# A change to a kernel

A Trainium2 kernel in raw Bass. Each change is traced through the code before it is run; then its result is given, and at the end why.

## The inputs

The reference program's inputs, by name, type and shape:

~~~text
x: float32 [32, 56, 128]
ctx_1024: float32 [32, 1500, 128]
mask_BxS2_bk0: bool [32, 1500]
L0_attn_in_proj_w: float32 [512, 128]
L0_attn_A_log: float32 [256, 16]
L0_attn_B_mat: float32 [256, 16]
L0_attn_C_mat: float32 [256, 16]
L0_attn_out_proj_w: float32 [128, 256]
L0_attn_ln_w: float32 [128]
L0_attn_ln_b: float32 [128]
L0_xattn_ln_x_g: float32 [128]
L0_xattn_ln_x_b: float32 [128]
L0_xattn_ln_l_g: float32 [128]
L0_xattn_ln_l_b: float32 [128]
L0_xattn_q_gamma: float32 [64]
L0_xattn_k_gamma: float32 [64]
L0_xattn_W_q: float32 [128, 128]
L0_xattn_W_kv: float32 [128, 256]
L0_xattn_W_out: float32 [128, 128]
L0_xattn_b_out: float32 [128]
L0_ffn_router_w: float32 [8, 128]
L0_ffn_w1: float32 [128, 1024]
L0_ffn_w2: float32 [1024, 128]
L1_attn_norm_scale: float32 [128]
L1_attn_in_proj_w: float32 [128, 512]
L1_attn_in_proj_b: float32 [512]
L1_attn_out_proj_w: float32 [256, 128]
L1_attn_out_proj_b: float32 [128]
L1_attn_dt_in_w: float32 [256, 64]
L1_attn_dt_in_b: float32 [64]
L1_attn_dt_out_w: float32 [64, 256]
L1_attn_dt_out_b: float32 [256]
L1_attn_b_proj_w: float32 [256, 16]
L1_attn_b_proj_b: float32 [16]
L1_attn_c_proj_w: float32 [256, 16]
L1_attn_c_proj_b: float32 [16]
L1_attn_conv_kernel: float32 [4, 256]
L1_attn_conv_bias: float32 [256]
L1_attn_a_log: float32 [256, 16]
L1_attn_d: float32 [256]
L1_attn_dt_bias: float32 [256]
L1_xattn_Wq: float32 [128, 128]
L1_xattn_bq: float32 [128]
L1_xattn_Wkv: float32 [128, 256]
L1_xattn_bkv: float32 [256]
L1_xattn_Wp: float32 [128, 128]
L1_xattn_bp: float32 [128]
L1_ffn_gate_weight: float32 [8, 128]
L1_ffn_e_score_correction_bias: float32 [8]
L1_ffn_gate_proj: float32 [8, 64, 128]
L1_ffn_up_proj: float32 [8, 64, 128]
L1_ffn_down_proj: float32 [8, 128, 64]
~~~

## The kernel

This version passes the check below. Parts that the changes do not touch are left out, as marked.

~~~python
from contextlib import ExitStack, contextmanager
import numpy as np
import concourse.bass as bass
from concourse import mybir
ALU = mybir.AluOpType
ACT = mybir.ActivationFunctionType
F32 = mybir.dt.float32
BF16 = mybir.dt.bfloat16
U8 = mybir.dt.uint8
AX = mybir.AxisListType.X
RMAX = bass.bass_isa.ReduceOp.max
P = 128
B, L, D = 32, 56, 128
T = B * L
T2 = 2 * L
NT = T // T2
NC = 4
CH = T // NC
BC = B // NC
TPC = NT // NC
INNER = 256
DS = 16
S2 = 1500
KP = 125
KT = S2 // KP
NX = 4
E = 8
# ... lines 28 to 30 left out
class Counted:
    def __init__(self, sem):
        self.sem, self.base = sem, 0
    def __call__(self, count):
        return self.base + count
def wait_apart(eng, sem, count, spare):
    eng.wait_ge(sem, count)
    eng.sem_inc(spare)
class Core:
    def __init__(self, nc, dram, out, ctx):
        self.nc, self.dram, self.out, self.ctx = nc, dram, out, ctx
        self.counted = {}
        self.apart = self.sem("apart")
    def sb(self, name, shape, dt=F32):
        return self.ctx.enter_context(self.nc.sbuf_tensor(name, shape, dt))
    def sem(self, name):
        return self.ctx.enter_context(self.nc.semaphore(name))
# ... lines 48 to 52 left out
def scope(core, stage):
    with ExitStack() as ctx:
        def sb(name, shape, dt=F32):
            return ctx.enter_context(core.nc.sbuf_tensor(f"{stage}_{name}", shape, dt))
        def psum(name, shape, dt=F32):
            return ctx.enter_context(core.nc.psum_tensor(f"{stage}_{name}", shape, dt))
        yield sb, psum
# ... lines 60 to 64 left out
def stage_constants(core):
    nc = core.nc
    core.ident = core.sb("ident", [P, P])
    core.ones = core.sb("ones", [P, P])
    core.eps_ln = core.sb("eps_ln", [P, 1])
    core.eps_rms = core.sb("eps_rms", [P, 1])
    core.selector = core.sb("selector", [96, 32, P], BF16)
    core.x_tm = core.sb("x_tm", [T2, NT, D])
    core.xT = core.sb("xT", [D, T])
    zeroed, loaded = core.sem("const_zeroed"), core.sem("const_loaded")
    with nc.Block() as block:
        @block.gpsimd
        def _(pool):
            pool.memset(core.ident[:, :], 0.0).then_inc(zeroed, 1)
            pool.memset(core.ones[:, :], 1.0)
            pool.memset(core.eps_ln[:, :], LN_EPS)
            pool.memset(core.eps_rms[:, :], 1e-6)
            pool.wait_ge(zeroed, 1)
            pool.affine_select(out=core.ident[:, :], in_=core.ident[:, :], compare_op=ALU.not_equal,
                               fill=1.0, base=0, pattern=[[-1, P]], channel_multiplier=1)
        @block.sync
        def _(sp):
            sp.dma_start(core.x_tm[:, :, :], core.dram["x"].rearrange("b t d -> (b t) d")
                         .rearrange("(n p) d -> p n d", p=T2)).then_inc(loaded, 16)
            sp.wait_ge(loaded, 16)
def stage_norm(core, name, project=None, factor=1.0, rms=False, gain=None, shift=None,
# ... lines 91 to 93 left out
    roots, scales, normed, turned, kept = (core.shared(s) for s in ("n_roots", "n_scales", "n_normed", "n_turned", "n_kept"))
    squared = core.shared("n_squared")
    with scope(core, name) as (sb, psum):
# ... lines 97 to 99 left out
        keep = core.x_tm if residual else sb("keep", [T2, NT, D])
# ... lines 101 to 105 left out
        with nc.Block() as block:
            @block.tensor
            def _(pe):
                for c in range(NC + 2):
# ... lines 110 to 114 left out
                    if c >= 2 and outT:
# ... lines 116 to 119 left out
                        last.then_inc(turned.sem, 1)
            @block.vector
            def _(ve):
# ... lines 123 to 142 left out
                def scale_and_offset(c):
                    tiles = slice(c * TPC, (c + 1) * TPC)
# ... lines 145 to 149 left out
                def take(c):
                    ve.wait_ge(turned.sem, turned(c + 1))
                    if gain is None:
                        ve.tensor_copy(outT(c)[0], outT(c)[1](xt[:, c, 0:CH]))
                    elif shift is None:
                        ve.tensor_scalar(outT(c)[0], outT(c)[1](xt[:, c, 0:CH]), gain, None, ALU.mult)
                    else:
                        ve.tensor_scalar(outT(c)[0], outT(c)[1](xt[:, c, 0:CH]), gain, shift, ALU.mult, ALU.add)
                for c in range(NC + 3):
                    if c < NC:
                        statistics(c)
                    if 1 <= c < NC + 1:
                        scale_and_offset(c - 1)
                    if c >= 3 and outT:
                        take(c - 3)
            @block.scalar
            def _(act):
                eps = core.eps_rms if rms else core.eps_ln
                for c in range(NC + 1):
                    if c < NC:
                        tiles = slice(c * TPC, (c + 1) * TPC)
                        if rms:
                            act.wait_ge(squared.sem, squared(2 * c + 2))
                        else:
                            act.wait_ge(moments.sem, moments(c + 1))
                        act.activation(std[:, tiles], mv[:, tiles, 1], ACT.Sqrt, bias=eps[0:T2, :]).then_inc(roots.sem, 1)
                    if c:
                        act.wait_ge(scales.sem, scales(2 * c))
                        for n in range((c - 1) * TPC, c * TPC):
                            last = act.activation(keep[:, n, :], z[:, n, :], ACT.Identity,
                                                  bias=offset[:, n:n + 1], scale=rstd[:, n:n + 1])
                        last.then_inc(normed.sem, 1)
            if final:
                @block.sync
                def _(sp):
                    rows = core.out.rearrange("b t d -> (b t) d").rearrange("(n p) d -> p n d", p=T2)
                    for c in range(NC):
                        tiles = slice(c * TPC, (c + 1) * TPC)
                        sp.wait_ge(normed.sem, normed(c + 1))
                        sp.dma_start(rows[:, tiles, :], keep[:, tiles, :]).then_inc(kept.sem, 16)
                    sp.wait_ge(kept.sem, kept(16 * NC))
        projected.base += NC if project else 0
        added.base += NC if project else 0
        stats.base += NC
        moments.base += NC
        squared.base += 2 * NC if rms else 0
        roots.base += NC
        scales.base += 2 * NC
        normed.base += NC
# ... lines 199 to 222 stand in the diff
        c_gp = sb2("c_gp", [NG, 2, P])
        cA = sb2("cA", [P, 2, NG])
        mine = sb2("mine", [P, CPG])
        a_col = sb2("a_col", [P, 1])
        with nc.Block() as block:
            @block.sync
            def _(sp):
                sp.dma_start(win[:, :], d["L0_attn_in_proj_wT"]).then_inc(loads, 16)
                sp.dma_start(lnw[:, :], d["L0_attn_ln"]).then_inc(loads, 16)
# ... lines 232 to 247 stand in the diff
                    pool.memset(mine[:, :], 1.0).then_inc(built, 1)
                    pool.memset(cexp[:, :, :], 0.0).then_inc(built, 1)
                    pool.wait_ge(built, 1)
                    pool.affine_select(out=mine[:, :], in_=mine[:, :], compare_op=ALU.is_ge, fill=0.0,
                                       base=0, pattern=[[-DS, CPG]], channel_multiplier=1).then_inc(built, 1)
                    pool.wait_ge(built, 3)
                    pool.affine_select(out=mine[:, :], in_=mine[:, :], compare_op=ALU.is_ge, fill=0.0,
# ... lines 255 to 284 stand in the diff
                        ve.tensor_tensor(eb[:, h, :, :, :].rearrange("p j i s -> p (j i) s"),
                                         over(spread[:, :].unsqueeze(2), [P, RB, DS]),
                                         over(bcol[:, h, :].unsqueeze(1), [P, RB, DS]), ALU.mult)
                    ve.wait_ge(got, 2)
                    ve.tensor_scalar(cA[:, 1, :], cA[:, 1, :], -0.01, -10.0, ALU.min, ALU.max).then_inc(got, 1)
# ... lines 290 to 352 stand in the diff
                        at = (g % (RB // CPG)) * CPG
                        last = pool.tensor_scalar(cexp[:, g, at:at + CPG], mine[:, :], cA[:, 0, g:g + 1], None, ALU.mult)
                    last.then_inc(made_cexp, 1)
                    pool.memset(selector[:, :, :], 0.0).then_inc(made_selector, 1)
                    for part in range(3):
                        pool.wait_ge(made_selector, 1 + part)
                        pool.affine_select(out=selector[:, :, :], in_=selector[:, :, :], compare_op=ALU.not_equal,
                                           fill=1.0, base=-32 * part, pattern=[[-1, 32], [0, P]],
# ... lines 361 to 455 stand in the diff
VW = DH + 1
HINV = 1.0 / D
def stage_attention(core):
    nc, d = core.nc, core.dram
    with scope(core, "b") as (sb, psum):
        mk = sb("mk", [D, D])
        mv_ext = sb("mv_ext", [D, HB, VW])
        qw = sb("qw", [D, B, QR])
        qblk = sb("qblk", [P, B, HB, L])
        klT = sb("klT", [P, T])
        vl = sb("vl", [L, B, HB, VW])
        aT = sb("aT", [HB * DH, T])
        wout = sb("wout", [HB * DH, D])
        bout = sb("bout", [T2, D])
        negmask = sb("negmask", [B, S2], BF16)
        onehot = sb("onehot", [B, B, QR], BF16)
        xc = sb("xc", [KP, NX, KT, D])
        loads = [core.sem(f"b_load{x}") for x in range(NX)]
        stage_latents(core, mk, mv_ext, qw, qblk, klT, vl, wout, bout, negmask, onehot, xc, loads)
        with scope(core, "bm") as (sb2, _):
            att = sb2("att", [P, B, DH])
            with scope(core, "bl") as (sb3, psum3):
                stage_context(core, sb3, psum3, mk, mv_ext, qw, qblk, klT, vl, att, negmask, onehot, xc, loads)
            heads_to_features(core, "bh", att, aT, None, bout)
        def project(pe, n, out):
            return pe.matmul(out, aT[:, n * T2:(n + 1) * T2], wout[:, :], start=True, stop=True)
        stage_norm(core, "bn", project=project, outT=by_batch(core.xT))
def context_in(core):
    return core.dram["ctx_1024"].rearrange("b (p k) f -> b p k f", k=KT)
def stage_latents(core, mk, mv_ext, qw, qblk, klT, vl, wout, bout, negmask, onehot, xc, ctx_loads):
    nc, d = core.nc, core.dram
    with scope(core, "bq") as (sb, psum):
        w = sb("w", [D, 3, D])
        lng = sb("lng", [D, 4])
        gam = sb("gam", [L, 2, DH])
        lT = sb("lT", [D, T])
        mask8 = sb("mask8", [B, S2], U8)
        loads = core.sem("bq_loads")
        with nc.Block() as block:
            @block.sync
            def _(sp):
# ... lines 497 to 501 left out
                sp.dma_start(wout[:, :], d["L0_xattn_W_out"]).then_inc(loads, 16)
# ... lines 503 to 506 left out
            def _(ve):
                ve.memset(qblk[:, :, :, :], 0.0)
                ve.memset(vl[:, :, :, DH:VW], 1.0)
                ve.memset(mv_ext[:, :, DH:VW], HINV)
                ve.tensor_copy(onehot[:, :, :], over(core.ident[0:B, 0:B].unsqueeze(2), [B, B, QR]))
                ve.wait_ge(loads, 8 * 16)
                ve.tensor_scalar(negmask[:, :], mask8[:, :], 1.0, -NEG, ALU.subtract, ALU.mult)
        stage_norm(core, "bln", residual=False, gain=lng[:, 2:3], shift=lng[:, 3:4], outT=by_batch(lT))
        with scope(core, "bw") as (sb2, psum2):
# ... lines 516 to 523 left out
            qT = sb2("qT", [P, T])
            ps = psum2("ps", [P, 8, 512])
            g = {s: core.sem(f"bw_{s}") for s in ("fold", "mean", "m", "qkv", "taken", "sq", "sq_last", "ss", "root", "inv", "unit",
                                                  "turned", "copied", "wide", "kept", "mkt", "mktc")}
            with nc.Block() as block:
                @block.sync
                def _(sp):
                    for n in range(NX):
                        sp.dma_start(xc[:, n, :, :], context_in(core)[n]).then_inc(ctx_loads[n], 16)
                @block.tensor
                def _(pe):
# ... lines 535 to 538 left out
                    for c in range(NC + 2):
# ... lines 540 to 545 left out
                        if c == 0:
                            pe.wait_ge(g["m"], 2)
                            pe.transpose(ps[:, 5, 0:D], mk[:, :], core.ident[:, :]).then_inc(g["mkt"], 1)
                        if c >= 2:
                            done = c - 2
                            pe.wait_ge(g["unit"], 2 * done + 3)
                            for which in range(2):
# ... lines 553 to 558 left out
                                last.then_inc(g["turned"], 1)
# ... lines 560 to 569 left out
                def _(pool):
                    pool.memset(mkT[:, :, :], 0.0).then_inc(g["mktc"], 1)
                    for c in range(NC - 1):
                        of = slice(c * BC, (c + 1) * BC)
                        pool.wait_ge(g["taken"], 2 * (c + 1) * BC)
                        pool.tensor_tensor(sq[:, of, :, :], qk[:, of, :, :], qk[:, of, :, :], ALU.mult).then_inc(g["sq"], 1)
                @block.scalar
                def _(act):
                    def root(c):
                        of = slice(c * BC, (c + 1) * BC)
                        act.wait_ge(g["ss"], c + 1)
                        act.activation(inv[:, of, :], ss[:, of, :], ACT.Sqrt, scale=1.0 / DH).then_inc(g["root"], 1)
                    for b in range(B):
                        act.wait_ge(g["qkv"], b + 1)
                        act.activation(qk[:, b, :, :], ps[0:L, 1 + b % 4, 0:2 * D].rearrange("p (k d) -> p k d", d=DH),
                                       ACT.Copy).then_inc(g["taken"], 1)
                        act.activation(vl[:, b, :, 0:DH], ps[0:L, 1 + b % 4, 2 * D:3 * D].rearrange("p (h d) -> p h d", d=DH),
                                       ACT.Copy).then_inc(g["taken"], 1)
                        if b == BC - 1:
                            act.wait_ge(g["mkt"], 1)
                            act.wait_ge(g["mktc"], 1)
                            for h in range(HB):
                                rows = slice(h * DH, (h + 1) * DH)
                                act.activation(mkT[rows, h, :], ps[rows, 5, 0:D], ACT.Copy).then_inc(g["mktc"], 1)
# ... lines 594 to 599 left out
                    for n in range(HB * NC):
                        c, h = n // HB, n % HB
                        act.wait_ge(g["wide"], n + 1)
                        act.activation(qw[:, c * BC:(c + 1) * BC, h * L:(h + 1) * L],
                                       ps[:, 1 + n % 4, 0:CH].rearrange("p (b t) -> p b t", t=L), ACT.Copy).then_inc(g["kept"], 1)
                @block.vector
                def _(ve):
# ... lines 607 to 616 left out
                    def sums(c):
                        of = slice(c * BC, (c + 1) * BC)
                        if c < NC - 1:
                            ve.wait_ge(g["sq"], c + 1)
                        else:
                            ve.wait_ge(g["sq_last"], 1)
                        ve.tensor_reduce(ss[:, of, :], sq[:, of, :, :], AX, ALU.add).then_inc(g["ss"], 1)
                    def unit(c):
                        of = slice(c * BC, (c + 1) * BC)
                        ve.wait_ge(g["root"], c + 1)
                        ve.tensor_scalar(inv[:, of, :], inv[:, of, :], 1e-8, None, ALU.max).then_inc(g["inv"], 1)
                        ve.wait_ge(g["inv"], 2 * c + 1)
                        ve.reciprocal(inv[:, of, :], inv[:, of, :]).then_inc(g["inv"], 1)
# ... lines 630 to 635 left out
                    def keep(c):
                        ve.wait_ge(g["turned"], 2 * c + 1)
                        src = ps[:, 6, 0:CH]
                        ve.tensor_copy(qT[:, c * CH:(c + 1) * CH], src)
                        for h in range(HB):
                            rows = slice(h * DH, (h + 1) * DH)
# ... lines 642 to 644 left out
                        ve.wait_ge(g["turned"], 2 * c + 2)
# ... lines 646 to 654 left out
def stage_context(core, sb, psum, mk, mv_ext, qw, qblk, klT, vl, att, negmask, onehot, xc, ctx_loads):
# ... lines 656 to 658 left out
    KS = KT // SUB
# ... lines 660 to 685 left out
    def run(eng, step, steps=STEPS):
# ... lines 687 to 701 left out
    with nc.Block() as block:
        @block.sync
        def _(sp):
            def load(n, k):
                sp.wait_ge(s["mix"], n - NX + 1)
                sp.dma_start(xc[:, k % NX, :, :], ctx_dram[bass.ds(n, 1)].rearrange("a p k f -> p (a k) f")
                             if not isinstance(n, int) else ctx_dram[n]).then_inc(ctx_loads[k % NX], 16)
            with sp.Fori(0, (B - NX) // NX) as i:
                for j in range(NX):
                    load(i * NX + (NX + j), j)
        @block.gpsimd
        def _(pool):
# ... lines 714 to 720 left out
            def step(n, k):
# ... lines 722 to 727 left out
                if a_part(k):
                    wait_apart(pool, s["shift"], 2 * n + 2, core.apart)
# ... lines 730 to 733 left out
                if b_part(k):
# ... lines 735 to 737 left out
                    wait_apart(pool, s["top"], n, core.apart)
# ... lines 739 to 741 left out
        def _(ve):
# ... lines 743 to 747 left out
            def step(n, k):
# ... lines 749 to 758 left out
                if a_part(k):
                    wait_apart(ve, s["stats"], n + 1, core.apart)
# ... lines 761 to 763 left out
                if d_part(k):
                    ve.wait_ge(s["rden"], n - 2)
                    for h in range(HB):
                        rows = slice(h * DH, h * DH + L)
# ... lines 768 to 806 left out
        def _(act):
            load_tables(nc, act, LN_EXP_TABLES)
            def roots(n, buf):
# ... lines 810 to 812 left out
                act.activation(rstd[:, buf, :], rstd[:, buf, :], ACT.Exp, scale=-0.5).then_inc(s["rstd"], 1)
            def step(n, k):
                if a_part(k) and k == 0:
                    act.wait_ge(s["const"], 7)
                if b_part(k):
                    buf = (k - 1) % 2
                    act.activation(kl[:, buf, :], klT[:, bass.ds((n - 1) * L, L)], ACT.Copy).then_inc(s["kl"], 1)
                    for u in range(SUB + 1):
                        if u < SUB:
                            act.wait_ge(s["turned"], n * SUB - SUB + u + 1)
                            act.activation(xcT[:, buf, u * KS * KP:(u + 1) * KS * KP], pX[:, (k - 1 + u) % 2, 0:KS * KP],
                                           ACT.Copy).then_inc(s["xcT"], 1)
# ... lines 825 to 835 left out
                if a_part(k):
                    wait_apart(act, s["shift"], 2 * n + 2, core.apart)
# ... lines 838 to 844 left out
                if b_part(k):
                    act.wait_ge(s["floor"], n)
                    act.activation(inv[:, buf, :, :], ss[:, buf, :, :], ACT.Ln, scale=1.0 / DH).then_inc(s["lninv"], 1)
                    act.wait_ge(s["lninv"], n)
                    act.activation(inv[:, buf, :, :], inv[:, buf, :, :], ACT.Exp, scale=-0.5).then_inc(s["inv"], 1)
                if c_part(k):
# ... lines 851 to 855 left out
                    act.activation(mixT[:, :].rearrange("p (h q) -> p h q", h=HB)[:, :, 0:L],
                                   pO[:, mix_at].rearrange("p (h q) -> p h q", h=HB), ACT.Copy).then_inc(s["mixT"], 1)
            run(act, step)
        @block.tensor
        def _(pe):
# ... lines 861 to 866 left out
            def step(n, k):
                if b_part(k):
# ... lines 869 to 872 left out
                    def turn(u):
# ... lines 874 to 878 left out
                        last.then_inc(s["turned"], 1)
                    def keys(u):
# ... lines 881 to 883 left out
                        for r in range(KS):
                            at = slice((u * KS + r) * KP, (u * KS + r + 1) * KP)
# ... lines 886 to 927 left out
def rank_below(ve, s, values, earlier, lots, rank, n, limit, out):
    shape = [T2, NT, n, n]
    other, own = over(values.unsqueeze(2), shape), over(values.unsqueeze(3), shape)
    ve.tensor_tensor(lots[0], other, own, ALU.is_gt).then_inc(s.sem, 1)
# ... lines 932 to 942 left out
def stage_router(core, name, weights_T, bias, groups, parts, beside):
    nc = core.nc
    with scope(core, name) as (sb, psum):
# ... lines 946 to 959 left out
        loads, built, logits, probs, cut, turned = (core.sem(f"{name}_{x}") for x in ("loads", "built", "logits", "probs", "cut", "turned"))
        chain = core.shared("router_chain")
        with nc.Block() as block:
            @block.sync
            def _(sp):
                sp.dma_start(wr[:, :], weights_T).then_inc(loads, 16)
                if bias is not None:
                    sp.dma_start(bias_row[:, :], bias.partition_broadcast(T2)).then_inc(loads, 16)
                beside["sync"](sp)
            @block.gpsimd
            def _(pool):
                pool.memset(earlier[:, :, :], 1.0).then_inc(built, 1)
                pool.wait_ge(built, 1)
                pool.affine_select(out=earlier[:, :, :], in_=earlier[:, :, :], compare_op=ALU.is_ge, fill=0.0,
                                   base=-1, pattern=[[1, E], [-1, E]], channel_multiplier=0).then_inc(built, 1)
# ... lines 975 to 992 left out
            def _(act):
                act.wait_ge(logits, 1)
                act.activation(prob[:, :, :], ps[0:T2, 4, 0:NT * E].rearrange("p (n e) -> p n e", e=E),
                               ACT.Sigmoid).then_inc(probs, 1)
                beside["scalar"](act)
                for c in range(NC):
                    act.wait_ge(turned, c + 1)
                    act.activation(parts[:, c * CH:(c + 1) * CH], ps[0:96, c, 0:CH], ACT.Copy)
# ... lines 1001 to 1048 left out
def stage_experts0(core):
    nc, d = core.nc, core.dram
    with scope(core, "f0") as (sb, psum):
# ... lines 1052 to 1056 left out
        loads, up, rects, wide, weighted = (core.sem(f"f0_{x}") for x in ("loads", "up", "rects", "wide", "weighted"))
# ... lines 1058 to 1088 left out
            def _(pe):
                for n in range(NC * E):
                    c, e, _ = unit(n)
                    if n >= 4:
                        pe.wait_ge(weighted, n - 3)
                    pe.matmul(pw[:, n % 4, 0:CH], core.selector[:, e, :], parts[:, c * CH:(c + 1) * CH], start=True,
                              stop=True).then_inc(wide, 1)
            @block.vector
            def _(ve):
                for n in range(NC * E):
                    ve.wait_ge(wide, n + 1)
                    ve.tensor_tensor(unit(n)[2], unit(n)[2], pw[:, n % 4, 0:CH], ALU.mult).then_inc(weighted, 1)
        def project(pe, n, out):
            for e in range(E):
                last = pe.matmul(out, hidden[:, e, n * T2:(n + 1) * T2], w2[:, e, :], start=(e == 0), stop=(e == E - 1))
            return last
        stage_norm(core, "f0n", project=project, outT=None)
def stage_experts1(core):
    nc, d = core.nc, core.dram
    PR = E // 2
    half = P // 2
    def both(r):
        return core.selector[:, :, :].rearrange("k r m -> k (r m)")[:, r * P + half:(r + 1) * P + half]
    with scope(core, "f1") as (sb, psum):
# ... lines 1113 to 1117 left out
        gate = sb("gate", [P, 2, CH])
        pg = psum("pg", [P, 2, 512])
        pu = psum("pu", [P, 1, 512])
        loads, gates, ups, opened, taken, mixed, wide, weighted = (
            core.sem(f"f1_{x}") for x in ("loads", "gates", "ups", "opened", "taken", "mixed", "wide", "weighted"))
# ... lines 1123 to 1158 left out
            def _(pe):
                for n in range(NC * PR):
                    c, e, _ = unit(n)
                    if n >= 4:
                        pe.wait_ge(weighted, n - 3)
                    pe.matmul(pw[:, n % 4, 0:CH], both(2 * e), parts[:, c * CH:(c + 1) * CH], start=True,
                              stop=True).then_inc(wide, 1)
            @block.vector
            def _(ve):
                for n in range(NC * PR):
                    ve.wait_ge(wide, n + 1)
                    ve.tensor_tensor(unit(n)[2], unit(n)[2], pw[:, n % 4, 0:CH], ALU.mult).then_inc(weighted, 1)
        def project(pe, n, out):
            for e in range(PR):
                last = pe.matmul(out, hidden[:, e, n * T2:(n + 1) * T2], wd[:, e, :], start=(e == 0), stop=(e == PR - 1))
            return last
        stage_norm(core, "f1n", project=project, final=True)
def stage_mamba(core):
# ... lines 1177 to 1179 left out
    with scope(core, "m") as (sb, psum):
# ... lines 1181 to 1186 left out
        wout = sb("wout", [P, H2, D])
        bout = sb("bout", [T2, D])
        BIAS_U, BIAS_Z, CONV_B, DT_B, DT_B2, SKIP, TAP = 0, 1, 2, 3, 4, 5, 6
        with scope(core, "mi") as (sb2, _):
            xnT = sb2("xnT", [D, T])
            scale = sb2("scale", [D, 1])
            win = sb2("win", [D, 2 * INNER])
# ... lines 1194 to 1201 left out
                def _(ve):
                    ve.memset(wbc[:, :, :], 0.0)
# ... lines 1204 to 1216 left out
            with nc.Block() as block:
                @block.sync
                def _(sp):
                    for p in range(3):
                        for k, w in enumerate(("b", "c")):
                            at = slice(32 * p + DS * k, 32 * p + DS * (k + 1))
                            sp.dma_start(wbc[:, :, at], d[f"L1_attn_{w}_proj_w"].rearrange("(h p) s -> p h s", p=P)).then_inc(loads, 16)
                            sp.dma_start(bcb[at, :], d[f"L1_attn_{w}_proj_b"].rearrange("(p a) -> p a", a=1)).then_inc(loads, 16)
                    sp.wait_ge(loads, 21 * 16)
# ... lines 1226 to 1242 left out
            with scope(core, "mip") as (_, psum2), nc.Block() as block:
                ps = psum2("ps", [P, 8, 512])
                @block.gpsimd
                def _(pool):
                    pool.tensor_scalar(bout[:, :], bout[:, :], 0.5, None, ALU.mult).then_inc(s["bias"], 1)
                    pool.wait_ge(s["bias"], 1)
                    pool.tensor_tensor(core.x_tm[:, :, :], core.x_tm[:, :, :], over(bout[:, :].unsqueeze(1), [T2, NT, D]),
                                       ALU.add)
# ... lines 1251 to 1276 left out
                def _(act):
# ... lines 1278 to 1301 left out
                    for h in range(H2):
                        act.wait_ge(s["low_e"], h + 1)
                        for m, (scale_of, _, out) in enumerate(quadratics):
                            act.activation(out[:, h, :], e1[:, h, :], ACT.Square, bias=roots[:, m:m + 1],
                                           scale=scale_of).then_inc(s["squares"], 1)
# ... lines 1307 to 1359 left out
        gT = sb("gT", [P, H2, T])
# ... lines 1361 to 1486 left out
        def project(pe, n, out):
            for h in range(H2):
                last = pe.matmul(out, gT[:, h, n * T2:(n + 1) * T2], wout[:, h, :], start=(h == 0), stop=(h == H2 - 1))
            return last
# ... lines 1491 to 1502 left out
LP = 64
# ... lines 1504 to 1509 left out
        def _(pe):
            for b in range(B):
                g, r = b // 4, b % 4
                if g >= 2 and r == 0:
                    pe.wait_ge(took.sem, took(2 * (g - 1)))
                last = pe.transpose(ps[0:64, g % 2, r * P:(r + 1) * P], att[:, b, :], core.ident[:, :])
                if r == 3:
                    last.then_inc(moved.sem, 1)
        @block.gpsimd
        def _(pool):
            pool.tensor_tensor(core.x_tm[:, :, :], core.x_tm[:, :, :], over(out_bias[:, :].unsqueeze(1), [T2, NT, D]), ALU.add)
# ... lines 1521 to 1555 left out
            loads, built, pre, got = (core.sem(f"cl_{x}") for x in ("loads", "built", "pre", "got"))
# ... lines 1557 to 1559 left out
                def _(sp):
                    for dst, src in ((wqkv[:, 0, :], d["L1_xattn_Wq"]), (wqkv[:, 1:3, :], d["L1_xattn_Wkv"].rearrange("i (k o) -> i k o", k=2)),
                                     (bqk[:, :], d["L1_xattn_bqk"]), (cT[:, :], d["ctx_headT"]),
                                     (wp[:, :], d["L1_xattn_Wp_split"]), (bv[:, :], d["L1_xattn_bv_split"]),
                                     (bp[:, :], d["L1_xattn_bp"].partition_broadcast(T2))):
                        sp.dma_start(dst, src).then_inc(loads, 16)
                    sp.wait_ge(loads, 7 * 16)
# ... lines 1567 to 1721 left out
        def project(pe, n, out):
            return pe.matmul(out, aT[:, n * T2:(n + 1) * T2], wp[:, :], start=True, stop=True)
# ... lines 1724 to 1726 left out
        core = Core(nc, dram, out, ctx)
# ... lines 1728 to 1763 left out
    inputs = {k: np.asarray(v) for k, v in inputs.items()}
# ... lines 1765 to 1775 left out
~~~

## The check

Each version is built for the chip and then run in the instruction-level simulator with its race detector on. The run must end, and the outputs must be finite and agree with the reference within bounds. A version can fail by a data race, a semaphore race, a deadlock, NaN or inf, wrong values, a read of memory that it has not written, or a refusal by the build. The simulator fills memory that was never written with NaN and refuses most reads of bytes that still belong to an earlier tile. The race detector takes semaphore waits and drains, with what follows from them, as order. Queue order serves between TensorE's matmuls and transposes, except in the row-tile case below; on another engine it does not order a compute instruction's write after an earlier compute instruction's read, whatever the distance. It also counts as data races, when nothing orders them, two engines on one PSUM bank and 32-partition quadrant, reads included; two matmuls from different row tiles of one tiling mode into one bank and quadrant; and two Pool instructions in which different Q7 cores both read or both write the same 16 partitions, the cores being counted from each operand's start partition. A wait on an engine's compute instruction covers its earlier compute instructions. Most reads of SBUF or PSUM bytes last written under another tensor's name are refused, padding included.

## Change 1, to the kernel above

~~~diff
--- before.py
+++ after.py
@@ -199,24 +199,32 @@
         turned.base += NC if outT else 0
 def by_batch(xT):
     return lambda c: (xT[:, c * CH:(c + 1) * CH], lambda ap: ap)
-GB = 4
-NB = INNER * DS // P // GB
+NG = INNER * DS // P
+CPG = P // DS
+RB = 32
+TC = 4
+NCH = L // TC
+RC = 3
+W = NG * B
+def pair_of_chunks(c):
+    other = NCH - 1 - c
+    return slice(c, other + 1, other - c) if c < other else slice(c, other - 1 if other else None, other - c)
 def stage_scan(core):
     nc, d = core.nc, core.dram
-    NG = INNER * DS // P
-    CPG = P // DS
     with scope(core, "l0s") as (sb, psum):
         xnT = sb("xnT", [D, L, B])
-        yT = sb("yT", [P, 2, L, B])
+        gT = sb("gT", [P, 2, T])
+        wout = sb("wout", [P, 2, D])
         win = sb("win", [D, 2 * INNER])
         lnw = sb("lnw", [D, 2])
         loads, loads2 = core.sem("l0s_loads"), core.sem("l0r_loads")
         scan_scope = ExitStack()
         sb2, _ = scan_scope.enter_context(scope(core, "l0r"))
-        u = sb2("u", [P, 2, L, 2, GB * B])
-        RB = 32
+        u = sb2("u", [P, RC, TC, 2, W])
+        yT = sb2("yT", [P, 2, NCH, TC * B])
+        gate = sb2("gate", [P, 2, NCH, TC * B])
         xs = sb2("xs", [P, 2, L, B])
-        eb = sb2("eb", [P, 2, 4, CPG, DS])
+        eb = sb2("eb", [P, 2, RB // CPG, CPG, DS])
         cexp = sb2("cexp", [P, NG, RB])
         bcol = sb2("bcol", [P, 2, DS])
         spread = sb2("spread", [P, RB])
@@ -232,16 +240,20 @@
                 sp.dma_start(bcol[:, :, :], d["L0_attn_B_mat"].rearrange("(h p) s -> p h s", p=P)).then_inc(loads2, 16)
                 sp.dma_start(c_gp[:, 0, :], d["L0_attn_C_mat"].rearrange("(g i) s -> g (i s)", i=CPG)).then_inc(loads2, 16)
                 sp.dma_start(c_gp[:, 1, :], d["L0_attn_A_log"].rearrange("(g i) s -> g (i s)", i=CPG)).then_inc(loads2, 16)
+                sp.dma_start(wout[:, :, :], d["L0_attn_out_proj_wT"].rearrange("(h p) d -> p h d", p=P)).then_inc(loads2, 16)
                 sp.wait_ge(loads, 32)
         stage_norm(core, "l0n", residual=False, gain=lnw[:, 0:1], shift=lnw[:, 1:2],
                    outT=lambda c: (xnT[:, :, c * BC:(c + 1) * BC].rearrange("p t b -> p b t"),
                                    lambda ap: ap.rearrange("p (b t) -> p b t", t=L)))
         with scan_scope, scope(core, "l0rp") as (_, psum2):
             pu = psum2("pu", [P, 4, 512])
-            py = psum2("py", [P, 4, 512])
-            built, turned, got, spreads, x_made = (core.sem(f"l0r_{s}") for s in ("built", "turned", "got", "spreads", "x_made"))
-            step_done, u_made, filled_outer, filled_middle = (core.sem(f"l0r_{s}") for s in ("step", "u_made", "outer", "middle"))
-            y_read, y_taken = (core.sem(f"l0r_{s}") for s in ("y_read", "y_taken"))
+            py = psum2("py", [P, 2, 512])
+            pg = psum2("pg", [P, 2, 512])
+            built, turned, got, spreads = (core.sem(f"l0r_{s}") for s in ("built", "turned", "got", "spreads"))
+            made_selector, made_cexp = core.sem("l0r_selector"), core.sem("l0r_cexp")
+            step_done, u_made, filled = (core.sem(f"l0r_{s}") for s in ("step", "u_made", "filled"))
+            y_made, y_taken, y_gated = (core.sem(f"l0r_{s}") for s in ("y_made", "y_taken", "y_gated"))
+            x_made, x_kept = core.sem("l0r_x_made"), core.sem("l0r_x_kept")
             with nc.Block() as block:
                 @block.gpsimd
                 def _(pool):
@@ -255,30 +267,18 @@
                                        base=DS - 1, pattern=[[DS, CPG]], channel_multiplier=-1).then_inc(built, 1)
                 @block.tensor
                 def _(pe):
-                    pe.wait_ge(loads2, 48)
+                    pe.wait_ge(loads2, 64)
                     for k in range(2):
                         pe.transpose(pu[:, 0, k * NG:(k + 1) * NG], c_gp[:, k, :], core.ident[0:NG, 0:NG]).then_inc(turned, 1)
-                    for h in range(2):
-                        for c in range(NC):
-                            bank = py[:, c, 0:CH] if h == 0 else pu[:, c, 0:CH]
-                            if h and c == 0:
-                                pe.wait_ge(got, 2)
-                            pe.matmul(bank, win[:, h * P:(h + 1) * P], xnT[:, c * 14:(c + 1) * 14, :],
-                                      start=True, stop=True).then_inc(x_made, 1)
                 @block.scalar
                 def _(act):
                     act.wait_ge(turned, 2)
-                    act.activation(cA[:, 0, :], pu[:, 0, 0:NG], ACT.Copy).then_inc(got, 1)
+                    act.activation(cA[:, 0, :], pu[:, 0, 0:NG], ACT.Copy, scale=0.5).then_inc(got, 1)
                     act.activation(cA[:, 1, :], pu[:, 0, NG:2 * NG], ACT.Exp).then_inc(got, 1)
-                    for k in range(2 * NC):
-                        h, c = k // NC, k % NC
-                        act.wait_ge(x_made, k + 1)
-                        bank = py[:, c, 0:CH] if h == 0 else pu[:, c, 0:CH]
-                        act.activation(xs[:, h, c * 14:(c + 1) * 14, :], bank.rearrange("p (t b) -> p t b", b=B), ACT.Copy)
                 @block.vector
                 def _(ve):
-                    ve.wait_ge(loads2, 48)
-                    ve.tensor_reduce(spread[:, :], core.ident[:, :].rearrange("p (q c) -> p c q", q=4), AX,
+                    ve.wait_ge(loads2, 64)
+                    ve.tensor_reduce(spread[:, :], core.ident[:, :].rearrange("p (q c) -> p c q", q=P // RB), AX,
                                      ALU.add).then_inc(spreads, 1)
                     ve.wait_ge(spreads, 1)
                     for h in range(2):
@@ -290,63 +290,80 @@
                     ve.wait_ge(got, 3)
                     ve.tensor_reduce(a_col[:, :], cA[:, 1, :], AX, ALU.min, negate=True)
             selector = core.selector
-            made_selector, made_cexp = core.sem("l0r_selector"), core.sem("l0r_cexp")
-            per_block = 2 * 2 * (L - 1) + 2
-            QT = L // NC
-            middle, outer = (1, 2), (0, 3)
-            filled = {middle: filled_middle, outer: filled_outer}
-            copies = 2 * 2 * GB
-            def fill_order(k):
-                return (outer, middle) if k == 0 else (middle, outer)
-            read_of = [(filled[quarters], k * copies + 2 * (i + 1))
-                       for k in range(NB) for quarters in fill_order(k) for i in range(2 * GB)]
-            def scanned(k, step):
-                return k * per_block + 2 + 4 * step
-            def half_done(k):
-                return k % (NB // 2) == NB // 2 - 1
-            def group(k, gl):
-                return (k // (NB // 2)) * (NG // 2) + gl * (NB // 2) + k % (NB // 2)
+            half_way = NCH // 2
+            WAVES = 4
+            FILLS = WAVES * 4
+            def scanned(t):
+                return 2 + 4 * t
+            def wave(w):
+                return w // 2, 2 * (w % 2)
+            quarters = [(h, q) for q in (0, 3) for h in range(2)] + [(h, q) for q in (1, 2) for h in range(2)]
+            def projection(k):
+                h, q = quarters[k] if k < 8 else ((k - 8) // NC, (k - 8) % NC)
+                bank = (pg, pg, py, py)[k % 4][:, k % 2, 0:CH] if k < 8 else pg[:, k % 2, 0:CH]
+                return h, q, bank
             with nc.Block() as block:
                 @block.tensor
                 def _(pe):
-                    def inputs_of(k, quarters, n):
-                        half = k // (NB // 2)
-                        for c in quarters:
-                            for gl in range(GB):
-                                if n >= 4:
-                                    pe.wait_ge(*read_of[n - 4])
-                                rows = slice(gl * RB, (gl + 1) * RB)
-                                pe.matmul(pu[:, n % 4, 0:CH], eb[rows, half, k % (NB // 2), :, :],
-                                          xs[rows, half, c * QT:(c + 1) * QT, :], start=True, stop=True).then_inc(u_made, 1)
-                                n += 1
-                        return n
-                    def sums_of(k, c):
-                        pe.wait_ge(step_done, scanned(k, (c + 1) * QT - 1))
-                        for r in range(2):
-                            bank = NC - 1 - c if r else c
-                            for gl in range(GB):
-                                h = u[:, k % 2, c * QT:(c + 1) * QT, r, gl * B:(gl + 1) * B]
-                                last = pe.matmul(py[gl * RB:(gl + 1) * RB, bank, 0:CH], cexp[:, group(k, gl), :],
-                                                 h[:, ::-1, :] if r else h,
-                                                 start=(k % (NB // 2) == 0 and c < 2), stop=(half_done(k) and c >= 2))
-                        return last
-                    n_u = 0
-                    for k in range(2):
-                        for quarters in fill_order(k):
-                            n_u = inputs_of(k, quarters, n_u)
-                    for k in range(NB):
-                        if k == 0:
+                    def project(k):
+                        h, q, bank = projection(k)
+                        if 4 <= k < 8:
+                            pe.wait_ge(x_kept, k - 3)
+                        elif k >= 8:
+                            pe.wait_ge(x_kept, k - 1)
+                        at = (h if k < 8 else 2 + h) * P
+                        pe.matmul(bank, win[:, at:at + P], xnT[:, q * 14:(q + 1) * 14, :], start=True,
+                                  stop=True).then_inc(x_made, 1)
+                    def inputs(c):
+                        if c in (0, RC):
+                            pe.wait_ge(x_kept, 8 if c else 4)
+                        for w in range(WAVES):
+                            half, j0 = wave(w)
+                            for j in range(2):
+                                for gl in range(4):
+                                    n = c * FILLS + w * 4 + gl
+                                    if j == 0 and n >= 4:
+                                        pe.wait_ge(filled, n - 3)
+                                    rows = slice(gl * RB, (gl + 1) * RB)
+                                    out = pu[:, gl, :].rearrange("p (t r j b) -> p j r t b", t=TC, r=2, j=2)[:, j]
+                                    x = xs[rows, half, :, :].rearrange("p (c t) b -> p c t b", t=TC)[:, pair_of_chunks(c)]
+                                    last = pe.matmul(out, eb[rows, half, j0 + j, :, :], x, start=True, stop=True)
+                                    if j == 1:
+                                        last.then_inc(u_made, 1)
+                    def sums(c):
+                        bank = c % 2
+                        pe.wait_ge(step_done, scanned(c * TC + TC - 1))
+                        if c == 0:
                             pe.wait_ge(made_cexp, 1)
-                        if k == NB // 2:
-                            pe.wait_ge(y_taken, NC)
-                        sums_of(k, 0)
-                        sums_of(k, 1)
-                        sums_of(k, 2).then_inc(y_read, 1)
-                        if k + 2 < NB:
-                            n_u = inputs_of(k + 2, middle, n_u)
-                        sums_of(k, 3).then_inc(y_read, 1)
-                        if k + 2 < NB:
-                            n_u = inputs_of(k + 2, outer, n_u)
+                        if half_way + 2 <= c:
+                            pe.wait_ge(y_gated, 2 * (c - 1 - half_way))
+                        elif c >= 2:
+                            pe.wait_ge(y_taken, c - 1)
+                        if c >= half_way:
+                            pe.wait_ge(y_taken, NCH - c)
+                            pe.matmul(py[:, bank, :], core.ident[:, :], yT[:, :, pair_of_chunks(c), :], start=True, stop=False)
+                        for half in range(2):
+                            for j in range(4):
+                                for gl in range(4):
+                                    g = half * (NG // 2) + gl * 4 + j
+                                    h = u[:, c % RC, :, :, g * B:(g + 1) * B].rearrange("p t r b -> p r t b")
+                                    out = py[gl * RB:(gl + 1) * RB, bank, half * 2 * TC * B:(half + 1) * 2 * TC * B]
+                                    last = pe.matmul(out, cexp[:, g, :], h, start=(c < half_way and j == 0),
+                                                     stop=(j == 3 and (c < half_way or half == 1)))
+                        last.then_inc(y_made, 1)
+                    for k in range(4):
+                        project(k)
+                    inputs(0)
+                    for k in range(4, 8):
+                        project(k)
+                    inputs(1)
+                    inputs(2)
+                    for k in range(8, 16):
+                        project(k)
+                    for c in range(NCH):
+                        sums(c)
+                        if c + RC < NCH:
+                            inputs(c + RC)
                 @block.gpsimd
                 def _(pool):
                     for g in range(NG):
@@ -361,95 +378,77 @@
                                            channel_multiplier=1).then_inc(made_selector, 1)
                 @block.scalar
                 def _(act):
-                    def fill(k, quarters, n):
-                        for c in quarters:
-                            for gl in range(GB):
+                    def keep(k):
+                        h, q, bank = projection(k)
+                        act.wait_ge(x_made, k + 1)
+                        to = (xs if k < 8 else gate)[:, h].rearrange("p a b -> p (a b)")[:, q * CH:(q + 1) * CH]
+                        act.activation(to, bank, ACT.Copy if k < 8 else ACT.Silu).then_inc(x_kept, 1)
+                    def fill(c):
+                        if c >= RC:
+                            act.wait_ge(y_made, c - RC + 1)
+                            act.wait_ge(step_done, scanned((c - RC + 1) * TC))
+                        for w in range(WAVES):
+                            half, j0 = wave(w)
+                            for gl in range(4):
+                                n = c * FILLS + w * 4 + gl
                                 act.wait_ge(u_made, n + 1)
-                                src = pu[:, n % 4, 0:CH].rearrange("p (t b) -> p t b", b=B)
-                                at = slice(gl * B, (gl + 1) * B)
-                                t0 = c * QT
-                                act.activation(u[:, k % 2, t0:t0 + QT, 0, at], src, ACT.Copy).then_inc(filled[quarters], 1)
-                                back = u[:, k % 2, L - t0 - QT:L - t0, 1, at][:, ::-1, :]
-                                act.activation(back, src, ACT.Copy).then_inc(filled[quarters], 1)
-                                n += 1
-                        return n
-                    def keep_sums(half, quarters):
-                        for c in quarters:
-                            act.activation(yT[:, half, c * QT:(c + 1) * QT, :],
-                                           py[:, c, 0:CH].rearrange("p (t b) -> p t b", b=B),
-                                           ACT.Copy, scale=0.5).then_inc(y_taken, 1)
-                    n = 0
-                    for k in range(2):
-                        for quarters in fill_order(k):
-                            n = fill(k, quarters, n)
-                    for k in range(NB):
-                        for m, quarters in enumerate((middle, outer)):
-                            act.wait_ge(y_read, 2 * k + m + 1)
-                            if half_done(k):
-                                keep_sums(k // (NB // 2), quarters)
-                            if k + 2 < NB:
-                                if m == 0:
-                                    act.wait_ge(step_done, scanned(k, 3 * QT))
-                                n = fill(k + 2, quarters, n)
+                                at = (half * (NG // 2) + gl * 4 + j0) * B
+                                act.activation(u[:, c % RC, :, :, at:at + 2 * B].rearrange("p t r x -> p (t r) x"),
+                                               pu[:, gl, :].rearrange("p (a x) -> p a x", x=2 * B),
+                                               ACT.Copy).then_inc(filled, 1)
+                    for k in range(4):
+                        keep(k)
+                    fill(0)
+                    for k in range(4, 8):
+                        keep(k)
+                    fill(1)
+                    fill(2)
+                    for k in range(8, 16):
+                        keep(k)
+                    for c in range(NCH):
+                        if c < half_way:
+                            act.wait_ge(y_made, c + 1)
+                            act.activation(yT[:, :, pair_of_chunks(c), :],
+                                           py[:, c % 2, :].rearrange("p (h r x) -> p h r x", h=2, r=2), ACT.Copy).then_inc(y_taken, 1)
+                        if c + RC < NCH:
+                            fill(c + RC)
                 @block.vector
                 def _(ve):
-                    w = GB * B
-                    with ve.Fori(0, NB // 2) as pair:
-                        for m in range(2):
-                            wait_apart(ve, filled_outer, pair * (2 * copies) + (m + 1) * copies, core.apart)
-                            x = u[:, m].rearrange("p t r x -> p t (r x)")
+                    def state(c, i, r):
+                        return u[:, c % RC, TC - 1 - i if r else i, r, :]
+                    def gated(c):
+                        ve.wait_ge(y_made, c + 1)
+                        for half in range(2):
+                            of = slice(half * 2 * TC * B, (half + 1) * 2 * TC * B)
+                            to = gT[:, half, :].rearrange("p (b c t) -> p c t b", t=TC, b=B)[:, pair_of_chunks(c)]
+                            ve.tensor_tensor(to, py[:, c % 2, of].rearrange("p (r t b) -> p r t b", r=2, t=TC),
+                                             gate[:, half, pair_of_chunks(c), :].rearrange("p r (t b) -> p r t b", b=B),
+                                             ALU.mult).then_inc(y_gated, 1)
+                    for c in range(NCH):
+                        ve.wait_ge(filled, (c + 1) * FILLS)
+                        if c == half_way:
+                            ve.wait_ge(x_kept, 16)
+                        for i in range(TC):
+                            t = c * TC + i
                             for r in range(2):
-                                first = x[:, 0, r * w:(r + 1) * w]
-                                ve.tensor_scalar(first, first, 10.0, -10.0, ALU.min, ALU.max).then_inc(step_done, 1)
-                            base = scanned(m, 0)
-                            for t in range(1, L):
-                                if t == QT:
-                                    wait_apart(ve, filled_middle, pair * (2 * copies) + (m + 1) * copies, core.apart)
-                                for r in range(2):
-                                    prev, cur = (x[:, t - 1 + i, r * w:(r + 1) * w] for i in range(2))
-                                    ve.wait_ge(step_done, pair * (2 * per_block) + (base + 4 * (t - 1) + r - 1))
-                                    ve.scalar_tensor_tensor(cur, prev, a_col[:, :], cur, ALU.mult,
+                                if t:
+                                    ve.wait_ge(step_done, scanned(t - 1) + r - 1)
+                                    prev = state(c, i - 1, r) if i else state(c - 1, TC - 1, r)
+                                    ve.scalar_tensor_tensor(state(c, i, r), prev, a_col[:, :], state(c, i, r), ALU.mult,
                                                             ALU.add).then_inc(step_done, 1)
-                                for r in range(2):
-                                    cur = x[:, t, r * w:(r + 1) * w]
-                                    ve.wait_ge(step_done, pair * (2 * per_block) + (base + 4 * (t - 1) + r + 1))
-                                    ve.tensor_scalar(cur, cur, 10.0, -10.0, ALU.min, ALU.max).then_inc(step_done, 1)
-        with scope(core, "l0g") as (sb2, psum2):
-            gate = sb2("gate", [P, 2, T])
-            gT = sb2("gT", [P, 2, T])
-            wout = sb2("wout", [P, 2, D])
-            made, opened, wl = (core.sem(f"l0g_{s}") for s in ("made", "opened", "loads"))
-            with scope(core, "l0gp") as (_, psum3), nc.Block() as block:
-                pg = psum3("pg", [P, 8, 512])
-                @block.sync
-                def _(sp):
-                    sp.dma_start(wout[:, :, :], d["L0_attn_out_proj_wT"].rearrange("(h p) d -> p h d", p=P)).then_inc(wl, 16)
-                    sp.wait_ge(wl, 16)
-                @block.tensor
-                def _(pe):
-                    for h in range(2):
-                        for c in range(NC):
-                            pe.matmul(pg[:, h * NC + c, 0:CH], win[:, INNER + h * P:INNER + (h + 1) * P],
-                                      xnT[:, c * 14:(c + 1) * 14, :], start=True, stop=True).then_inc(made, 1)
-                @block.scalar
-                def _(act):
-                    for k in range(2 * NC):
-                        act.wait_ge(made, k + 1)
-                        act.activation(gate[:, k // NC, (k % NC) * CH:(k % NC + 1) * CH], pg[:, k, 0:CH],
-                                       ACT.Silu).then_inc(opened, 1)
-                @block.vector
-                def _(ve):
-                    for k in range(2 * NC):
-                        h, c = k // NC, k % NC
-                        ve.wait_ge(opened, k + 1)
-                        ve.tensor_tensor(gT[:, h, :].rearrange("p (b t) -> p t b", t=L)[:, c * 14:(c + 1) * 14, :],
-                                         yT[:, h, c * 14:(c + 1) * 14, :],
-                                         gate[:, h, c * CH:(c + 1) * CH].rearrange("p (t b) -> p t b", b=B), ALU.mult)
-            def project(pe, n, out):
-                for h in range(2):
-                    last = pe.matmul(out, gT[:, h, n * T2:(n + 1) * T2], wout[:, h, :], start=(h == 0), stop=(h == 1))
-                return last
-            stage_norm(core, "l0p", project=project, outT=by_batch(core.xT))
+                            for r in range(2):
+                                if t:
+                                    ve.wait_ge(step_done, scanned(t - 1) + r + 1)
+                                ve.tensor_scalar(state(c, i, r), state(c, i, r), 10.0, -10.0, ALU.min,
+                                                 ALU.max).then_inc(step_done, 1)
+                        if c > half_way:
+                            gated(c - 1)
+                    gated(NCH - 1)
+        def project(pe, n, out):
+            for h in range(2):
+                last = pe.matmul(out, gT[:, h, n * T2:(n + 1) * T2], wout[:, h, :], start=(h == 0), stop=(h == 1))
+            return last
+        stage_norm(core, "l0p", project=project, outT=by_batch(core.xT))
 HB, DH = 2, 64
 QR = HB * L
 QP = HB * DH
~~~

### Trace

1. The diff in order.
 - Constants: NG=32, CPG=8, RB=32, TC=4, NCH=14, RC=3, W=1024. GB and NB go.
 - SBUF: `u` becomes [P,3,4,2,1024]. `yT` and `gate` are [P,2,14,128] inside l0r; `gT` and `wout` are in l0s.
 - Loads: a fourth DMA on `loads2`, whose waits become 64.
 - PSUM: `pu` 4 banks, `py` 2, `pg` 2. Semaphores are renamed.
 - First block: the input projections leave, and `cA[:, 0]` takes scale 0.5.
 - Second block: PE runs `project`, `inputs`, `sums`; ScalarE runs `keep`, `fill`; VectorE scans and gates by chunks. Block l0g goes.

2. Space. Bytes per partition in l0s/l0r: xnT 7168, gT 14336, wout 1024, win 2048, lnw 8, u 98304, yT 14336, gate 14336, xs 14336, eb 4096, cexp 4096, and bcol, spread, c_gp, cA, mine and a_col 128+128+1024+256+32+4. That gives 175660. Core tensors: ident and ones 1024, eps 8, selector 8192, x_tm 8192, xT 7168, together 24584. The sum is 200244. `stage_norm` l0n adds `keep` 8192 and small statistics, about 700, so about 209140. The Trainium skill (SBUF page) gives about 208 KiB usable, 212992. It fits by under 4 KiB if l0n holds no second full tile. Its left-out lines decide that; without `project`, x_tm can serve as `z`. PSUM is 4+2+2 = 8 banks.

3. Loads. bcol, c_gp twice and wout make 4×16 = 64, and both waiters ask 64. PE waited, so wout is landed for l0p. gT and wout outlive `scan_scope`.

4. First block. The transposes fill columns 0:32 and 32:64 of pu bank 0, and ScalarE waits `turned` 2. The 0.5 on C replaces the 0.5 formerly applied to y, which is linear. No remaining wait needed the removed `x_made` increments.

5. Projections. `quarters` = (0,0),(1,0),(0,3),(1,3),(0,1),(1,1),(0,2),(1,2). Banks for k=0..3 are pg0, pg1, py0, py1, and again for 4..7. k=4 waits `x_kept` 1, k=7 waits 4: the old content is read. k=8 (pg0, last held by k=4) waits 7, where 5 is needed. k=10 waits 9, which is keep(8). k=15 waits 14, which is keep(13). Gate columns start at (2+h)·128 = INNER + h·128. Can sums(0) overwrite py while keep(6) reads it? PE passed `x_kept` 14 first, so no.

6. Chunk pairs. c=0: slice(0,14,13) gives 0,13. c=6: 6,7. c=7: slice(7,5,-1) gives 7,6. c=12: slice(12,0,-11) gives 12,1. c=13: slice(13,None,-13) gives 13,0. The first is always the forward chunk and the second 13-c. Inputs 0..2 read times 0..11 and 44..55, all in quarters 0 and 3, covered by `x_kept` 4. inputs(3) reads 12..15 and 40..43 and waits 8.

7. Input matmuls. K=32 rows `gl`, 128 output partitions, N = 2·4·32 = 256, written to bank pu[gl] in layout (t r j b), 512 words. Could different row tiles share a bank? The bank is `gl` and the row tile is `gl`, so each bank has one row tile. Both j matmuls use start=True. The second clears bits, not data (PSUM page of the Trainium skill), and neither accumulates, so j=0's columns survive. For n=4, `filled` ≥ 1 means fill 0 of bank 0 finished; for n=223, ≥ 220 means fill 219 of bank 3. `u_made` on j=1 covers j=0, as PE completes in order.

8. Fill layout. (t r) has uniform step 1024 in `u`, and x=64 covers groups j0 and j0+1 at `half*16 + gl*4 + j0`. Four waves by four gl fill all 32 groups. Channels gl·32+j·8+i match `eb`, the cexp offset (g%4)·8 and output quadrant gl.

9. Scan counts. t=0 adds 2; scanned(1)=6; scanned(55)=222. At t=1 the updates wait 1 and 2 and produce 3 and 4; the clips wait 3 and 4 and produce 5 and 6. At t=2, r=0 waits 5, the clip of r=0. At t=28 (c=7) `prev` is state(6,3,r), in slot 0, while the current slot is 1. Backward uses TC-1-i, right for natural order inside chunk 13-c.

10. Slot reuse. fill(3) rewrites slot 0 and waits `y_made` 1 and `step_done` scanned(4)=18, past the updates that read state(0,3). fill(13) rewrites slot 1: `y_made` 11 is sums(10), and scanned(44)=178 is the first step of chunk 11. VectorE's later writes follow `filled`, so its own old reads are ordered through ScalarE.

11. py reuse. sums(2) waits `y_taken` 1, bank 0 copied out. sums(8) waits 7, chunk 6 copied out. sums(9) waits `y_gated` 2, both halves of gated(7) on bank 1. sums(13) waits 10, which is gated(11). ScalarE's copy of c or VectorE's gating of c runs beside sums(c+1), on the other bank. No bank conflict.

12. Accumulation. For c<7 each half starts at j=0. Half 1's start clears bits of the bank and quadrant, but half 0's group is finished. Is the identity seed at c≥7 cleared later? Every later matmul there has start=False, and the seed set all bits over 512 columns. sums(7) reads yT chunks 7 and 6, saved by c=6, with `y_taken` ≥ 7; sums(13) reads 13 and 0, saved by c=0. The saved r=1 part of chunk 7 is its backward sum, which the forward part completes. Column order half, r, t, b agrees on both sides. The last stop names only half 1's columns; the Trainium skill says `last_mm` has no observable effect on hardware.

13. Gating. gT viewed as (b c t) has index b·56+4c+t, the token order `project` needs. py is the only PSUM input. Out, py and gate are all [P,2,4,32]; three free dimensions also occur in `rank_below`. Gate is complete by `x_kept` 16 before chunk 7.

14. Deadlock. PE issues project 0-3, inputs 0, project 4-7, inputs 1-2, project 8-15, and ScalarE consumes in that order. Then sums(0) needs step 14, which needs only fill(0) and cexp. fill(3) needs step 18, from fill(1). Late: gated(12) at the end of chunk 13 needs `y_made` 13; sums(12) needs `y_gated` 8, gated(10), issued after chunk 11. gated(13) needs sums(13), which needs `y_gated` 10, gated(11), after chunk 12. No cycle. Each semaphore in the second block is incremented by one engine.

15. Forecast. No fault follows from the printed lines. Riskiest is refilling a u slot that the scan and the sums still read, closed by `act.wait_ge(step_done, scanned((c - RC + 1) * TC))` with the `y_made` wait. Remaining doubts are the narrow SBUF margin and the builder's handling of negative-step pair slices. A pass is expected.

Verdict before the run: it passes the check (chance of passing: 77 in 100).

### Result

The version passed the check. It also gave the right result on a Trainium2 chip.

## Why change 1 passed

A near version failed with a data race:

~~~text
RaceCondition: Single-core race (core 0)
WRITE(l0r_xs) without proper synchronization with prior op READ(l0r_xs) which is PE instruction #27, but this WRITE is only synchronized with PE instructions through #19.
Prior Instruction I-284 :  PE Matmult out=[dt.float32@l0rp_pu_set+32:[[2048, 128], [64, 2], [128, 4], [1, 32]]] in=[dt.float32@l0r_xs_set:[[3584, 32], [1664, 2], [1, 128]], dt.float32@l0r_eb_set+128:[[1024, 32], [1, 128]]] start_tensor_calc=True stop_tensor_calc=True tile_size=(32, 128) tile_position=(0, 0)  update:S[l0r_u_made]++1
[cut]
~~~

From that version to this one:

~~~diff
--- before.py
+++ after.py
@@ -316,4 +316,6 @@
                                   stop=True).then_inc(x_made, 1)
                     def inputs(c):
+                        if c in (0, RC):
+                            pe.wait_ge(x_kept, 8 if c else 4)
                         for w in range(WAVES):
                             half, j0 = wave(w)
@@ -347,5 +349,6 @@
                                     h = u[:, c % RC, :, :, g * B:(g + 1) * B].rearrange("p t r b -> p r t b")
                                     out = py[gl * RB:(gl + 1) * RB, bank, half * 2 * TC * B:(half + 1) * 2 * TC * B]
-                                    last = pe.matmul(out, cexp[:, g, :], h, start=(c < half_way and j == 0), stop=(j == 3))
+                                    last = pe.matmul(out, cexp[:, g, :], h, start=(c < half_way and j == 0),
+                                                     stop=(j == 3 and (c < half_way or half == 1)))
                         last.then_inc(y_made, 1)
                     for k in range(4):
~~~

The easiest place to break is the handover of `xs`. The input projections now share a Block with the matmuls that read `xs`; before, they stood in the earlier Block. ScalarE's `keep` writes `xs` and PE's `inputs` reads it, and `pe.wait_ge(x_kept, 8 if c else 4)` orders the two.

The near version lacked that wait. Its message names the read: `eb` offset 128, `pu` offset 32, tile position (0, 0), so wave 0, `gl` 0, j 1 of `inputs(0)`, reading elements 0:128 and 1664:1792. This is the fifth input matmul. If each matmul counts as one instruction, #27 puts `project(0)` at #19. The unnamed write is then likely `keep(0)`, elements 0:448, ordered only behind `x_made` 1. PE could read `xs` before it was filled. The rule, from the check and the message, is that a write and a read of the same bytes on two engines within one Block need a wait between them.

At 4, `keep(0)` to `keep(3)` have filled quarters 0 and 3, which hold the times 0..11 and 44..55 that chunks 0 to 2 read. At 8, all of `xs` is filled before `inputs(3)`. The changed `stop` condition has no part in an SBUF race.

The trace in hindsight. The forecast was right. Step 6 decided the guarded risk: it matched times 0..11 and 44..55 to `x_kept` 4, and `inputs(3)` to 8. Step 15 ranked the refill of `u` as riskiest; that is sound too (18 for `fill(3)`, 178 for `fill(13)`), but the near version broke at `xs`.

Step 14 has one false link: "needs step 14, which needs only fill(0) and cexp". `step_done` 14 needs no cexp; `made_cexp` gates `sums(0)` itself, and PE reaches `sums(0)` only after `inputs(1)`, `inputs(2)` and `project(15)`. The absence of a cycle still holds.

Step 2 rested on left-out lines of `stage_norm`. The result settles that the space fits and that the builder takes the negative-step pair slices.

To carry over. When projections move into the same Block as the matmuls that read their evacuated copy, check that the reading engine waits on the copy's semaphore, with a count that covers every slice read, and not only on PSUM bank reuse.
